# A change to a kernel

A Trainium2 kernel in raw Bass. Each change is traced through the code before it is run; then its result is given, and at the end why.

## The inputs

From the reference program:

~~~python
kernel_name = 'mk_conv_seq_d2_conv_nchw256_8c2a18'
~~~

The reference program's inputs, by name, type and shape:

~~~text
x: float32 [4, 256, 56, 56]
L0_conv_w1: float32 [128, 256]
L0_conv_b1: float32 [128]
L0_conv_g1: float32 [128]
L0_conv_be1: float32 [128]
L0_conv_w2: float32 [128, 4, 3, 3]
L0_conv_b2: float32 [128]
L0_conv_g2: float32 [128]
L0_conv_be2: float32 [128]
L0_conv_w3: float32 [32, 256, 4]
L0_conv_b3: float32 [32, 256]
L0_conv_g3: float32 [32, 256]
L0_conv_be3: float32 [32, 256]
L0_conv_g4: float32 [256]
L0_conv_be4: float32 [256]
L1_conv_Wq: float32 [256, 256]
L1_conv_Wk: float32 [256, 256]
L1_conv_Wv: float32 [256, 256]
L1_conv_gamma: float32 [1]
~~~

## The kernel

This version passes the check below. Parts that the changes do not touch are left out, as marked.

~~~python
import concourse.bass as bass
from concourse import mybir
F32 = mybir.dt.float32
F32R = mybir.dt.float32r
ALU = mybir.AluOpType
ACT = mybir.ActivationFunctionType
AX = mybir.AxisListType
PART = 128
BATCH, CIN, IMG = 4, 256, 56
HALVES = CIN // PART
PIX = IMG * IMG
PATHS, HDIM = 32, 4
ROWS = 8
CHUNK = ROWS * IMG
NCH = PIX // CHUNK
NALL = BATCH * NCH
TOTAL = BATCH * PIX
PADW = IMG + 2
TAPS = 9
EPS = 1e-5
BN6 = 6
BLOCKS = 4
BPATHS = PATHS // BLOCKS
BROWS = PART // BLOCKS
KROWS = 3 * BROWS + 2
PAIRRING = 4
N_ACT = 12
BY_ACT = [(2 * k + 1) * PATHS // (2 * N_ACT) for k in range(N_ACT)]
N_DVE = PATHS - N_ACT
ACTRING = 4
FINISH_AFTER = (4, 5)
MT = [PART] * 23 + [96, 96]
NMT = len(MT)
MOFF = [sum(MT[:i]) for i in range(NMT)]
QSUB = CHUNK // 4
SRING = 4
PRING = 3
LAG = 3
AT_SPREAD, AT_SCALE, AT_ADD, AT_RESIDUAL = 4, 8, 12, 20
ONE = 1
PIECE = 2 * CHUNK
PIECES = [PIECE, PIECE, PIECE, CHUNK]
UNITS = sum(2 * (w // CHUNK) for w in PIECES) + NMT
USLACK = 3
def conv_attention_kernel(nc, x, w1, b1, g1, be1, w2, b2, g2, be2, w3, b3, g3, be3, g4, be4,
                          wq, wk, wv, gamma, out):
    x_v = x.rearrange("b (k p) h w -> b p k (h w)", p=PART)
    s_spill = nc.dram_tensor("s_spill", (PART, HALVES, TOTAL), F32, kind="Internal").ap()
    base = (nc.sbuf_base + 31) // 32 * 32
    cursor = [base]
    def place(name, shape, dtype=F32, at=None):
        size = 4
        for n in shape[1:]:
            size *= n
        offset = cursor[0] if at is None else at
        if at is None:
            cursor[0] += (size + 31) // 32 * 32
        return nc.alloc_sbuf_tensor_at(name, list(shape), dtype, offset=offset)
    ident = place("ident", [PART, PART])
    ones = place("ones", [PART, PART])
    groups = place("groups", [PART, PART])
# ... lines 62 to 67 left out
    def c1(name, n=1):
        if name not in col:
            col[name] = (sum(w for _, w in col.values()), n)
            assert sum(w for _, w in col.values()) <= 64
        at, w = col[name]
        return vec[:, at:at + w]
# ... lines 74 to 84 left out
    bufs_at = cursor[0]
# ... lines 86 to 102 left out
    taps_lo = place("taps_lo", [PART, TAPS, PART], F32R)
    l0_end = cursor[0]
    w1_n = place("w1_n", [PART, CIN], at=pad_at[1])
    w2_n = place("w2_n", [PART, HDIM * TAPS], at=pad_at[1] + 1024)
    w3_n = place("w3_n", [PART, HALVES, PATHS * HDIM], at=pad_at[1] + 2048)
    wq_n = place("wq_n", [PART, HALVES, CIN], at=pad_at[1] + 4096)
    wk_n = place("wk_n", [PART, HALVES, CIN], at=pad_at[1] + 6144)
    wv_n = place("wv_n", [PART, HALVES, CIN], at=pad_at[1] + 8192)
    wide = HALVES * CHUNK * 4
    path_w = place("path_w", [KROWS, PATHS, CIN], F32R, at=l0_base)
    staged = [[place(f"staged{i}_{g}", [KROWS, CHUNK], F32R,
                     at=l0_base + PATHS * CIN * 4 + (i * BLOCKS + g) * CHUNK * 4)
               for g in range(BLOCKS)] for i in range(2)]
    bufs = [place(f"buf{i}", [PART, HALVES, CHUNK], at=bufs_at + i * wide)
            for i in range(6 + ACTRING)]
    assert bufs_at + len(bufs) * wide <= l0_end
    dve_sum, s_out, pool_sum = (bufs[i:i + 2] for i in (0, 2, 4))
    act_out = bufs[6:]
    x_again = [place(f"x_again{i}", [PART, HALVES, CHUNK], at=spare[i]) for i in range(2)]
    cursor[0] = l0_base
    t_hi = place("t_hi", [PART, HALVES, PIX], F32R)
    t_lo = place("t_lo", [PART, HALVES, PIX], F32R)
    v_hi = place("v_hi", [PART, NMT, CIN], F32R)
    v_lo = place("v_lo", [PART, NMT, CIN], F32R)
    scores_at = cursor[0]
    scores = place("scores", [PART, NMT, CHUNK])
    p_f = place("p_f", [PART, PRING, CHUNK])
# ... lines 130 to 143 left out
    l1_end = cursor[0]
    assert max(l0_end, l1_end) <= nc.sbuf_usable_end, (l0_end, l1_end, nc.sbuf_usable_end)
    xp_f = [place(f"xp_f{i}", [PART, HALVES, PIECE], at=scores_at + i * 3 * HALVES * PIECE * 4)
            for i in range(2)]
    xp_hi = [place(f"xp_hi{i}", [PART, HALVES, PIECE], F32R,
                   at=scores_at + (i * 3 + 1) * HALVES * PIECE * 4) for i in range(2)]
    xp_lo = [place(f"xp_lo{i}", [PART, HALVES, PIECE], F32R,
                   at=scores_at + (i * 3 + 2) * HALVES * PIECE * 4) for i in range(2)]
    ps = nc.alloc_psum_tensor("ps", [PART, 8, 512], F32)
    BANK_O, BANK_MAX, BANK_SUM = 4, 6, 7
    def sem(name):
        return nc.alloc_semaphore(name)
    zero = tmp[5][:, 0:PART]
    def y2t_slot(b):
        return y2_t[:, b % 2]
    def bank(n, width, parts):
        return ps[:, n, 0:width].rearrange("p (k n) -> p k n", k=parts)
    setup_parts = [(3, bank(5, 2 * CIN, 2), at_hi[:, :, :], at_lo[:, :, :]),
                   (4, bank(6, 2 * CIN, 2), wv_hi[:, :, :], wv_lo[:, :, :])]
    for n, t in enumerate(range(0, TAPS, 4)):
        w = min(4, TAPS - t)
        setup_parts.append((6 + n, bank(2 + n, w * PART, w), taps_hi[:, t:t + w],
                            taps_lo[:, t:t + w]))
    def proj_units():
        units = []
        for q, w in enumerate(PIECES):
            xh, xl = xp_hi[q % 2], xp_lo[q % 2]
            for c in range(w // CHUNK):
# ... lines 172 to 190 left out
    def ps_unit(at, unit):
        rows, width = unit[2].shape[0], unit[2].shape[-1]
        return ps[0:rows, at % SRING, 0:width]
    taps_made = sem("taps_made")
    zero_made = sem("zero_made")
    gram_free = sem("gram_free")
# ... lines 197 to 227 left out
    path_w_ready = sem("path_w_ready")
    path_rows_copied = sem("path_rows_copied")
    bias_ready = sem("bias_ready")
    ones_rows = sem("ones_rows")
    staged_in = [sem(f"staged_in{i}") for i in range(2)]
    x_again_in = [sem(f"x_again_in{i}") for i in range(2)]
    z_done = sem("z_done")
    dve_read = sem("dve_read")
    act_read = sem("act_read")
    pool_added = sem("pool_added")
    dve_added = sem("dve_added")
    s_ready = sem("s_ready")
    s_stats = sem("s_stats")
    s_stored = [sem(f"s_stored{i}") for i in range(2)]
    bn4_ready = sem("bn4_ready")
    xp_loaded = [sem(f"xp_loaded{i}") for i in range(2)]
    xp_normed = sem("xp_normed")
    xp_hi_done = sem("xp_hi_done")
    xp_split = sem("xp_split")
# ... lines 247 to 267 left out
    pv_done = sem("pv_done")
    l_done = sem("l_done")
# ... lines 270 to 276 left out
    N_WEIGHTS = 30
    def chunk_of(b, j):
        return y_raw[:, b, bass.ds(j * CHUNK, CHUNK)]
    def padded(t, b, row, rows, left):
        return t[:, b, bass.ds(row, rows), left:left + IMG]
    def xq_slot(t, i):
        return t[:, bass.ds(i, 1)].rearrange("p o k n -> p (o k) n")
    def out_at(b, j):
        return out.rearrange("b (k p) h w -> p k b (h w)", p=PART)[
            :, :, bass.ds(b, 1), bass.ds(j * CHUNK, CHUNK)].rearrange("p k o n -> p k (o n)")
    with nc.Block() as block:
        @block.sync
        def _(sp):
            for free in (out_stored, s_stored[0], s_stored[1]):
                sp.sem_inc(free, 16)
            def weight(dst, src):
                sp.dma_start(dst, src).then_inc(weights_loaded, 16)
            def column(v):
                return v.rearrange("(p o) -> p o", o=1)
# ... lines 296 to 314 left out
            for t, w in ((g3_b, g3), (be3_b, be3), (b3_b, b3)):
                for h in range(HDIM):
                    weight(t[h:PART:HDIM, :], w)
            weight(gamma_row[:, :], gamma.rearrange("(p o) -> p o", o=1))
            with sp.Fori(1, NCH) as j:
                for b in range(BATCH):
                    sp.wait_ge(conv1_done, j * BATCH + b - BATCH + 1)
                    sp.dma_start(x_ring[:, b], x_v[b][:, :, bass.ds(j * CHUNK, CHUNK)])\
                      .then_inc(x_loaded[b], 16)
            sp.wait_ge(path_w_ready, 1)
            sp.dma_start(path_w[BROWS:2 * BROWS].bitcast(F32), path_w[0:BROWS].bitcast(F32))\
             .then_inc(path_rows_copied, 16)
            sp.wait_ge(bias_ready, 1)
            for r, t in ((0, bias_hi), (1, bias_lo)):
                row = 3 * BROWS + r
                sp.dma_start(path_w[row:row + 1, :, :].bitcast(F32), t[0:PART:HDIM, :].bitcast(F32))\
                  .then_inc(path_rows_copied, 16)
            def load_chunk(j, b):
                i = b % 2
                for g in range(BLOCKS):
                    rows = slice(g * BROWS, (g + 1) * BROWS)
                    for r, t in ((0, y2_hi), (1, y2_lo), (2, y2_hi)):
                        sp.dma_start(staged[i][g][r * BROWS:(r + 1) * BROWS, :].bitcast(F32),
                                     t[rows, b, bass.ds(j * CHUNK, CHUNK)].bitcast(F32))\
                          .then_inc(staged_in[i], 16)
                sp.dma_start(x_again[i][:, :, :], x_v[b][:, :, bass.ds(j * CHUNK, CHUNK)])\
                  .then_inc(x_again_in[i], 16)
            sp.wait_ge(y2_split, NALL)
            sp.wait_ge(gram_done, 1)
            sp.wait_ge(ones_rows, 2 * BLOCKS)
            load_chunk(0, 0)
            load_chunk(0, 1)
            def finish(j, b, following):
                sp.wait_ge(s_ready, 2 + j * BATCH + b + 1)
                sp.dma_start(s_spill[:, :, bass.ds(b * PIX + j * CHUNK, CHUNK)],
                             s_out[b % 2][:, :, :]).then_inc(s_stored[b % 2], 16)
                if following:
                    load_chunk(*following)
# ... lines 353 to 364 left out
            def store_out(b, j):
                sp.wait_ge(out_added, ONE + b * NCH + j + 1)
                sp.dma_start(out_at(b, j), o_buf[:, :, :]).then_inc(out_stored, 16)
            def load_for_stage(g):
                sp.wait_ge(xq_split, g + 1)
                sp.wait_ge(xq_loaded, g * 16 + 32)
                n = (g + 2) % NALL
                sp.dma_start(xq_slot(xq_f, g % 2),
                             s_spill[:, :, bass.ds(n * CHUNK, CHUNK)]).then_inc(xq_loaded, 16)
            def load_residual(g):
                sp.wait_ge(out_added, ONE + g)
                sp.dma_start(x_res[:, :, :], s_spill[:, :, bass.ds(g * CHUNK, CHUNK)])\
                  .then_inc(xr_loaded, 16)
            def batch(b, first):
                sp.wait_ge(sub_done, ONE + b * NCH * NMT)
                for q, w in enumerate(PIECES):
                    if q == 2 and not first:
                        store_out(b - 1, NCH - 1)
                    if q >= 2:
                        sp.wait_ge(xp_split, b * len(PIECES) + q - 1)
                    sp.dma_start(xp_f[q % 2][:, :, 0:w],
                                 s_spill[:, :, bass.ds(b * PIX + q * PIECE, w)])\
# ... lines 387 to 400 left out
        def _(pool):
            for free, n in ((pool_added, ACTRING), (sum_added, ONE), (out_added, ONE)):
                pool.sem_inc(free, n)
            pool.memset(ident[:, :], 0.0).then_inc(consts_made, 1)
            pool.memset(ones[:, :], 1.0).then_inc(consts_made, 1)
            pool.memset(groups[:, :], 1.0).then_inc(consts_made, 1)
            pool.wait_ge(consts_made, 3)
            pool.affine_select(out=ident[:, :], in_=ident[:, :], compare_op=ALU.not_equal, fill=1.0,
                               base=0, pattern=[[-1, PART]], channel_multiplier=1)\
                .then_inc(consts_made, 1)
            grid = groups[:, :].rearrange("p (a h) -> p a h", h=HDIM)
            pool.affine_select(out=grid, in_=grid, compare_op=ALU.is_ge, fill=0.0, base=0,
                               pattern=[[-HDIM, PATHS], [0, HDIM]], channel_multiplier=1)\
                .then_inc(consts_made, 1)
            pool.wait_ge(consts_made, 5)
            pool.affine_select(out=grid, in_=grid, compare_op=ALU.is_ge, fill=0.0, base=HDIM - 1,
                               pattern=[[HDIM, PATHS], [0, HDIM]], channel_multiplier=-1)\
                .then_inc(consts_made, 1)
            pool.memset(y1_hi[:, :, :, :].bitcast(F32), 0.0).then_inc(pad_zeroed, 1)
            pool.wait_ge(setup_done, 1)
            pool.memset(y1_lo[:, :, :, :].bitcast(F32), 0.0).then_inc(pad_zeroed, 1)
            pool.wait_ge(gram_done, 1)
            for i in range(2):
                for g in range(BLOCKS):
                    pool.memset(staged[i][g][3 * BROWS:KROWS, :].bitcast(F32), 1.0).then_inc(ones_rows, 1)
            with pool.Fori(0, NCH) as j:
                for b in range(BATCH):
                    i, n = b % 2, j * BATCH + b
                    pool.wait_ge(s_ready, n + 1)
                    for k in range(1, N_ACT):
                        pool.wait_ge(act_read, (n + 1) * N_ACT + k + 1)
                        if k > 1:
                            pool.wait_ge(pool_added, ACTRING + n * (N_ACT - 1) + k - 1)
                        pool.tensor_tensor(pool_sum[i][:, :, :],
                                           act_out[(b * N_ACT + k) % ACTRING][:, :, :],
                                           (act_out[b * N_ACT % ACTRING] if k == 1
                                            else pool_sum[i])[:, :, :],
                                           ALU.add).then_inc(pool_added, 1)
            def add_residual(g):
                pool.wait_ge(o_scaled, (g + 1) * HALVES)
                pool.wait_ge(xr_normed, g * HALVES + HALVES)
                pool.tensor_tensor(o_buf[:, :, :], o_buf[:, :, :], x_res[:, :, :], ALU.add)\
                    .then_inc(out_added, 1)
            def stage(g, late):
                for i in range(1, NMT):
                    m = MT[i]
                    if i == 1:
                        pool.wait_ge(l_done, ONE + g)
                    pool.wait_ge(exp_done, g * NMT + i + 1)
                    if i > 1:
                        pool.wait_ge(sum_added, ONE + g * (NMT - 1) + i - 1)
                    pool.tensor_tensor(p_sum[0:m, :], p_f[0:m, i % PRING],
                                       (p_f[0:m, 0] if i == 1 else p_sum[0:m, :]), ALU.add)\
# ... lines 454 to 462 left out
        def _(act):
            A = act.activation
            def root(k):
                act.wait_ge(var_ready, k + 1)
# ... lines 467 to 469 left out
            for count, src, hi, _ in setup_parts:
                act.wait_ge(setup_mm, count)
                A(hi, src, ACT.Copy).then_inc(setup_hi, 1)
            with act.Fori(0, NCH) as j:
                for b in range(BATCH):
# ... lines 475 to 493 left out
            with act.Fori(0, NCH) as j:
                for b in range(BATCH):
                    A(chunk_of(b, j), chunk_of(b, j), ACT.Relu, bias=c1("bias2"), scale=c1("scale2"))\
                        .then_inc(y2_act, 1)
            act.wait_ge(y2_mean, 1)
            with act.Fori(0, NCH) as j:
                for b in range(BATCH):
                    act.wait_ge(y2_turned, j * BATCH + b + 1)
                    A(y2_c[:, b], chunk_of(b, j), ACT.Identity, bias=c1("neg_mean2"))\
                        .then_inc(y2_centred, 1)
            root(2)
            A(tmp[2][:, :], tmp[1][:, :], ACT.Sqrt).then_inc(sd_ready, 1)
            act.wait_ge(cov_ready, 1)
            with act.Fori(0, NCH) as j:
                for b in range(BATCH):
                    n = j * BATCH + b
                    for k, p in enumerate(BY_ACT):
                        act.wait_ge(z_done, n * PATHS + p + 1)
                        if k == ACTRING:
                            act.wait_ge(pool_added, ACTRING + n * (N_ACT - 1) + 1)
                        elif k > ACTRING:
                            act.wait_ge(pool_added, ACTRING + n * (N_ACT - 1) + k - ACTRING)
                        else:
                            act.wait_ge(pool_added, n * (N_ACT - 1) + k + 1)
                        s = 2 * (p % PAIRRING)
                        A(act_out[(b * N_ACT + k) % ACTRING][:, :, :], ps[:, s:s + 2, 0:CHUNK],
                          ACT.Relu).then_inc(act_read, 1)
            for k in range(HALVES):
                root(3 + k)
                A(c1(f"sd4_{k}"), c1(f"var4_{k}"), ACT.Sqrt).then_inc(sd_ready, 1)
            act.wait_ge(bn4_ready, 1)
            with act.Fori(0, BATCH) as b:
                units = proj_units()
                at = 0
                for q, w in enumerate(PIECES):
                    act.wait_ge(xp_loaded[q % 2], b * 32 + (q // 2 + 1) * 16)
                    for k in range(HALVES):
# ... lines 531 to 541 left out
                def evac_out(g):
                    act.wait_ge(pv_done, ONE + (g + 1) * NMT)
                    act.wait_ge(out_stored, 16 + g * 16)
                    for k in range(HALVES):
                        A(o_buf[:, k], ps[:, BANK_O + k, 0:CHUNK], ACT.Copy).then_inc(o_evac, 1)
                def evac(n, i, free):
                    m = MT[i]
                    act.wait_ge(qk_done, n * NMT + i + 1)
                    act.wait_ge(sub_done, ONE + free)
                    A(scores[0:m, i], ps[0:m, i % SRING, 0:CHUNK], ACT.Copy).then_inc(s_evac, 1)
                def stage(g, ahead):
                    for i in range(NMT):
# ... lines 554 to 559 left out
                        if i == 0 or i >= PRING:
                            act.wait_ge(pv_done, ONE + g * NMT + (i - PRING + 1 if i else 0))
                        A(p_hi[0:m, i % PRING], p_f[0:m, i % PRING], ACT.Copy).then_inc(hi_done, 1)
                        if i == AT_RESIDUAL:
# ... lines 564 to 575 left out
        def _(dve):
            chain = [0]
            def link(ins):
                chain[0] += 1
                ins.then_inc(dve_step, 1)
                dve.wait_ge(dve_step, chain[0])
            def copy(dst, src):
                return dve.tensor_copy(dst, src)
            for free, n in ((y1_split, BATCH), (y2_t_ready, BATCH), (dve_read, N_DVE),
# ... lines 585 to 603 left out
            for k, (_, src, hi, lo) in enumerate(setup_parts):
                dve.wait_ge(setup_hi, k + 1)
                dve.tensor_tensor(lo, src, hi.bitcast(F32), ALU.subtract).then_inc(dve_step, 1)
                chain[0] += 1
            dve.wait_ge(dve_step, chain[0])
            dve.sem_inc(setup_done, 1)
            def per_chunk_stats(stored, seeded, counted):
                with dve.Fori(0, NCH) as j:
                    for b in range(BATCH):
                        dve.wait_ge(stored, j * BATCH + b + 1 + seeded)
                        dve.bn_stats(stats_at(0, j * BATCH + b), chunk_of(b, j)).then_inc(counted, 1)
            def stats_at(k, n):
                return stats[:, k, bass.ds(n, 1)].rearrange("p o s -> p (o s)")
            def bn_coefs(k, stats_k, g, be, scale, bias, var, sd, nth, mv):
                link(dve.bn_aggr(mv, stats_k))
                link(dve.tensor_scalar(var, mv[:, 1:2], EPS, None, ALU.add))
                dve.sem_inc(var_ready, 1)
                dve.wait_ge(sd_ready, nth + 1)
                link(dve.reciprocal(sd, sd))
                link(dve.tensor_tensor(scale, g, sd, ALU.mult))
                link(dve.tensor_tensor(c1("mean_scale"), mv[:, 0:1], scale, ALU.mult))
                link(dve.tensor_tensor(bias, be, c1("mean_scale"), ALU.subtract))
# ... lines 626 to 632 left out
            with dve.Fori(0, NCH) as j:
                for b in range(BATCH):
                    dve.wait_ge(y1_act, j * BATCH + b + 1)
                    src = y1_f[:, b].rearrange("p (r c) -> p r c", c=IMG)
                    copy(padded(y1_hi, b, j * ROWS + 1, ROWS, 1), src).then_inc(y1_hi_done, 1)
                    dve.wait_ge(y1_hi_done, j * BATCH + b + 1)
                    dve.tensor_tensor(padded(y1_lo, b, j * ROWS + 1, ROWS, 1), src,
# ... lines 640 to 655 left out
            with dve.Fori(0, NCH) as j:
                for b in range(BATCH):
# ... lines 658 to 660 left out
                    dve.wait_ge(y2_turned, BATCH + n + 1)
                    dve.wait_ge(gram_free, n + 1)
                    copy(y2t_slot(b), ps[0:QSUB, b, :]).then_inc(y2_t_ready, 1)
                    dve.wait_ge(y2_hi_done, n + 1)
# ... lines 665 to 681 left out
            dve.wait_ge(sd_ready, 3)
            link(dve.reciprocal(tmp[1][:, :], tmp[2][:, :]))
            link(dve.tensor_tensor(tmp[2][:, :], tmp[1][:, :], g3_b[:, :], ALU.mult))
            link(dve.tensor_tensor(tmp[3][:, :], w3_t[:, :], tmp[2][:, :], ALU.mult))
            link(copy(ws_hi[:, :], tmp[3][:, :]))
            link(dve.tensor_tensor(ws_lo[:, :], tmp[3][:, :], ws_hi[:, :].bitcast(F32),
                                   ALU.subtract))
            link(dve.tensor_tensor(tmp[4][:, :], tmp[5][:, :], tmp[2][:, :], ALU.mult))
            link(dve.tensor_tensor(tmp[5][:, :], tmp[4][:, :], be3_b[:, :], ALU.add))
            link(copy(bias_hi[:, :], tmp[5][:, :]))
            link(dve.tensor_tensor(bias_lo[:, :], tmp[5][:, :], bias_hi[:, :].bitcast(F32),
                                   ALU.subtract))
            dve.sem_inc(bias_ready, 1)
            for r, t in ((0, ws_hi), (2, ws_lo)):
                for g in range(BLOCKS):
                    rows = slice(g * BROWS, (g + 1) * BROWS)
                    link(dve.tensor_tensor(
                        path_w[r * BROWS:(r + 1) * BROWS, g * BPATHS:(g + 1) * BPATHS, :],
                        t[rows, :].bitcast(F32).unsqueeze(1)
                        .to_broadcast([BROWS, BPATHS, CIN]),
                        groups[rows, g * BROWS:(g + 1) * BROWS:HDIM].unsqueeze(2)
                        .to_broadcast([BROWS, BPATHS, CIN]), ALU.mult))
                if r == 0:
                    dve.sem_inc(path_w_ready, 1)
            dve.sem_inc(path_w_ready, 1)
            by_dve = [p for p in range(PATHS) if p not in BY_ACT]
            def paths_of(j, b, previous):
                n = j * BATCH + b
                dve.wait_ge(x_again_in[b % 2], (j * 2 + b // 2 + 1) * 16)
                for k, p in enumerate(by_dve):
                    dve.wait_ge(z_done, n * PATHS + p + 1)
                    s, acc = 2 * (p % PAIRRING), dve_sum[k % 2][:, :, :]
                    z = ps[:, s:s + 2, 0:CHUNK]
                    if k < 2:
                        dve.wait_ge(dve_added, ONE + n)
                    else:
                        dve.wait_ge(dve_read, (n + 1) * N_DVE + k - 1)
                    if k == 1:
                        dve.tensor_scalar(acc, z, 0.0, None, ALU.max).then_inc(dve_read, 1)
                    else:
                        dve.scalar_tensor_tensor(
                            acc, z, 0.0, x_again[b % 2][:, :, :] if k == 0 else acc,
                            ALU.max, ALU.add).then_inc(dve_read, 1)
                    if previous and k in FINISH_AFTER:
                        finish(*previous, FINISH_AFTER.index(k))
                dve.wait_ge(dve_read, (n + 2) * N_DVE)
                dve.wait_ge(s_stored[b % 2], 16 + (j * 2 + b // 2) * 16)
                dve.tensor_tensor(s_out[b % 2][:, :, :], dve_sum[0][:, :, :],
                                  dve_sum[1][:, :, :], ALU.add).then_inc(dve_added, 1)
            def finish(j, b, step):
                n, i = j * BATCH + b, b % 2
                if step == 0:
                    dve.wait_ge(dve_added, ONE + n + 1)
                    dve.wait_ge(pool_added, ACTRING + (n + 1) * (N_ACT - 1))
                    dve.tensor_tensor(s_out[i][:, :, :], s_out[i][:, :, :],
                                      pool_sum[i][:, :, :], ALU.add).then_inc(s_ready, 1)
                else:
                    dve.wait_ge(s_ready, 2 + n + 1)
                    for k in range(HALVES):
                        dve.bn_stats(stats_at(k, n), s_out[i][:, k]).then_inc(s_stats, 1)
            paths_of(0, 0, None)
            with dve.Fori(0, NCH - 1) as j:
                for b in range(1, BATCH):
# ... lines 745 to 757 left out
            def prep(g, slot):
                dve.wait_ge(xq_loaded, g * 16 + 16)
                for k in range(HALVES):
                    dve.tensor_scalar(slot(xq_f)[:, k], slot(xq_f)[:, k],
                                      c1("scale4", 2)[:, k:k + 1], c1("bias4", 2)[:, k:k + 1],
                                      ALU.mult, ALU.add).then_inc(xq_step, 1)
                dve.wait_ge(xq_step, g * 3 + 2)
                copy(slot(xq_hi), slot(xq_f)).then_inc(xq_step, 1)
                dve.wait_ge(xq_step, g * 3 + 3)
                dve.tensor_tensor(slot(xq_lo), slot(xq_f), slot(xq_hi).bitcast(F32), ALU.subtract)\
                    .then_inc(xq_split, 1)
            prep(0, lambda t: t[:, 0])
            prep(1, lambda t: t[:, 1])
            with dve.Fori(0, BATCH) as b:
                units = proj_units()
                at = 0
                def lows(q, at):
                    for u in (u for u in units if u[0] == q):
                        dve.wait_ge(proj_hi, b * UNITS + at + 1)
                        dve.tensor_tensor(u[3], ps_unit(at, u), u[2].bitcast(F32), ALU.subtract)\
                            .then_inc(proj_lo, 1)
                        at += 1
                    return at
                for q, w in enumerate(PIECES):
                    n = b * len(PIECES) + q
                    dve.wait_ge(xp_normed, n * HALVES + HALVES)
                    if q >= 2:
                        dve.wait_ge(proj_done, b * UNITS + sum(u[0] <= q - 2 for u in units))
                    i = q % 2
                    copy(xp_hi[i][:, :, 0:w], xp_f[i][:, :, 0:w]).then_inc(xp_hi_done, 1)
# ... lines 788 to 794 left out
                def running_max(n, i):
                    if i == 0:
                        return
                    m = MT[i]
                    dve.wait_ge(s_evac, ONE + n * NMT + i + 1)
                    if i > 1:
                        dve.wait_ge(max_done, n * (NMT - 1) + i - 1)
                    dve.tensor_tensor(row_max[0:m, :], scores[0:m, i],
                                      scores[0:m, 0] if i == 1 else row_max[0:m, :], ALU.max)\
                        .then_inc(max_done, 1)
                def low(g, i):
                    m = MT[i]
                    dve.wait_ge(hi_done, g * NMT + i + 1)
                    dve.tensor_tensor(p_lo[0:m, i % PRING], p_f[0:m, i % PRING],
                                      p_hi[0:m, i % PRING].bitcast(F32), ALU.subtract)\
                        .then_inc(lo_done, 1)
                def spread(values, out):
                    return dve.tensor_tensor(
                        out[:, :, :],
                        ident[0:QSUB, 0:QSUB].unsqueeze(1).to_broadcast([QSUB, 4, QSUB]),
                        values[:, :].unsqueeze(2).to_broadcast([QSUB, 4, QSUB]), ALU.mult)
                def maxima(g):
                    dve.wait_ge(max_turned, g + 1)
                    dve.tensor_reduce(max_q[:, :],
                                      ps[0:QSUB, BANK_MAX, :].rearrange("p (a n) -> p a n", a=4),
                                      AX.X, ALU.max).then_inc(maxq_done, 1)
                    dve.wait_ge(maxq_done, g + 1)
                    spread(max_q, diag).then_inc(diag_done, 1)
                def inverses(g):
                    dve.wait_ge(l_done, ONE + g + 1)
                    dve.reciprocal(inv_q[:, :], ps[0:QSUB, BANK_SUM, 0:4]).then_inc(inv_step, 1)
                    dve.wait_ge(inv_step, 2 * g + 1)
                    dve.tensor_scalar(inv_q[:, :], inv_q[:, :], c1("gamma")[0:QSUB], None,
                                      ALU.mult).then_inc(inv_step, 1)
                    dve.wait_ge(inv_step, 2 * g + 2)
                    spread(inv_q, inv_diag).then_inc(inv_diag_done, 1)
                def scale_out(g):
                    dve.wait_ge(inv_spread, g + 1)
                    for k in range(HALVES):
                        dve.wait_ge(o_evac, ONE + g * HALVES + k + 1)
                        dve.tensor_tensor(o_buf[:, k], o_buf[:, k], ps[:, BANK_SUM, 0:CHUNK],
                                          ALU.mult).then_inc(o_scaled, 1)
                def stage(g, ahead, late):
                    dve.wait_ge(maxb_done, g + 1)
# ... lines 839 to 866 left out
                with dve.Fori(1, NCH - 1) as j:
                    stage(b * NCH + j, True, True)
                stage(b * NCH + NCH - 1, False, True)
                scale_out(b * NCH + NCH - 1)
        @block.tensor
        def _(pe):
            def mm(out, lhsT, rhs, start=True, stop=True):
                return nc.tensor.matmul(out, lhsT, rhs, start=start, stop=stop)
            def products(out, pairs, first=True, last=True):
                for n, (lhsT, rhs) in enumerate(pairs):
                    ins = mm(out, lhsT, rhs, start=first and n == 0,
                             stop=last and n == len(pairs) - 1)
                return ins
            for free, n in ((gram_free, 2), (pv_done, ONE), (l_done, ONE)):
                pe.sem_inc(free, n)
            pe.wait_ge(consts_made, 6)
            pe.wait_ge(weights_loaded, 16 * N_WEIGHTS)
            for k in range(HALVES):
                ins = nc.tensor.transpose(ps[:, 0, k * PART:(k + 1) * PART],
                                          w1_n[:, k * PART:(k + 1) * PART], ident[:, :])
            ins.then_inc(setup_mm, 1)
            for k in range(HALVES):
                ins = nc.tensor.transpose(ps[:, 1, k * PART:(k + 1) * PART], w3_n[:, k, :],
                                          ident[:, :])
            ins.then_inc(setup_mm, 1)
            for k in range(HALVES):
                for q in range(HALVES):
                    ins = mm(ps[:, 5, k * CIN:(k + 1) * CIN], wk_n[:, q, k * PART:(k + 1) * PART],
                             wq_n[:, q, :], start=q == 0, stop=q == HALVES - 1)
            ins.then_inc(setup_mm, 1)
            for k in range(HALVES):
                for q in range(HALVES):
                    at = k * CIN + q * PART
                    ins = nc.tensor.transpose(ps[:, 6, at:at + PART],
                                              wv_n[:, q, k * PART:(k + 1) * PART], ident[:, :])
            ins.then_inc(setup_mm, 1)
            mm(ps[:, 7, 0:1], ones[0:1, :], gamma_row[:, :]).then_inc(setup_mm, 1)
            pe.wait_ge(taps_made, 1)
            for t in range(TAPS):
                ins = nc.tensor.transpose(ps[:, 2 + t // 4, (t % 4) * PART:(t % 4 + 1) * PART],
                                          taps_f[:, t, :], ident[:, :])
                if t % 4 == 3 or t == TAPS - 1:
                    ins.then_inc(setup_mm, 1)
            pe.wait_ge(setup_done, 1)
            with pe.Fori(0, NCH) as j:
# ... lines 912 to 916 left out
            def conv2(j, b, rows_ready):
                pe.wait_ge(y1_split, BATCH + rows_ready)
                pe.wait_ge(y2_stored, j * BATCH + b + 1)
                pairs = []
                for t in range(TAPS):
                    dy, dx = divmod(t, 3)
                    hi = padded(y1_hi, b, j * ROWS + dy, ROWS, dx)
                    lo = padded(y1_lo, b, j * ROWS + dy, ROWS, dx)
                    pairs += [(taps_hi[:, t], hi), (taps_hi[:, t], lo), (taps_lo[:, t], hi)]
                out = ps[:, b, 0:CHUNK].rearrange("p (r c) -> p r c", c=IMG)
                products(out, pairs).then_inc(conv2_done, 1)
# ... lines 928 to 935 left out
            with pe.Fori(0, NCH) as j:
                def turn(b):
                    pe.wait_ge(y2_centred, j * BATCH + b + 1)
                    pe.wait_ge(y2_t_ready, j * BATCH + b + 1)
                    for q in range(4):
                        ins = nc.tensor.transpose(ps[0:QSUB, b, q * PART:(q + 1) * PART],
                                                  y2_c[:, b, q * QSUB:(q + 1) * QSUB], ident[:, :])
                    ins.then_inc(y2_turned, 1)
                def gram_of(b):
                    pe.wait_ge(y2_t_ready, BATCH + j * BATCH + b + 1)
                    for q in range(4):
                        piece = y2t_slot(b)[:, q * PART:(q + 1) * PART]
                        ins = mm(gram, piece, piece, start=False, stop=False)
                    ins.then_inc(gram_free, 1)
                turn(0)
                for b in range(1, BATCH):
                    turn(b)
                    gram_of(b - 1)
                gram_of(BATCH - 1)
            mm(gram, zero, zero, start=False, stop=True).then_inc(gram_done, 1)
            pe.wait_ge(cov_ready, 1)
            mm(ps[:, 5, 0:CIN], tmp[0][:, 0:PART], w3_t[:, :]).then_inc(wcov_done, 1)
            mm(ps[:, 7, 0:CIN], groups[:, :], tmp[3][:, :])
            pe.wait_ge(cov_ready, 2)
            mm(ps[:, 6, 0:CIN], groups[:, :], tmp[1][:, :]).then_inc(wcov_done, 1)
            pe.wait_ge(path_w_ready, 2)
            pe.wait_ge(path_rows_copied, 48)
            with pe.Fori(0, NCH) as j:
                for b in range(BATCH):
                    n = j * BATCH + b
                    pe.wait_ge(staged_in[b % 2], (j * 2 + b // 2 + 1) * 16 * 3 * BLOCKS)
                    for p in range(PATHS):
                        last = (p - PAIRRING) % PATHS
                        round_ = n if p < PAIRRING else n + 1
                        if last in BY_ACT:
                            pe.wait_ge(act_read, round_ * N_ACT + BY_ACT.index(last) + 1)
                        else:
                            done = sum(q not in BY_ACT for q in range(last + 1))
                            pe.wait_ge(dve_read, round_ * N_DVE + done)
                        s = 2 * (p % PAIRRING)
                        for k in range(HALVES):
                            ins = mm(ps[:, s + k, 0:CHUNK], path_w[:, p, k * PART:(k + 1) * PART],
                                     staged[b % 2][p // BPATHS][:, :])
                        ins.then_inc(z_done, 1)
            with pe.Fori(0, BATCH) as b:
                pe.wait_ge(s_evac, ONE + b * NCH * NMT)
                for at, u in enumerate(proj_units()):
                    q = u[0]
                    pe.wait_ge(xp_split, b * len(PIECES) + q + 1)
                    pe.wait_ge(proj_lo, b * UNITS + at + 1)
                    products(ps_unit(at, u), u[1]).then_inc(proj_done, 1)
                pe.wait_ge(proj_lo, b * UNITS + UNITS + USLACK)
# ... lines 988 to 1000 left out
                def pv(g, i):
# ... lines 1002 to 1005 left out
                    for k in range(HALVES):
                        c = slice(k * PART, (k + 1) * PART)
                        ins = products(ps[:, BANK_O + k, 0:CHUNK],
# ... lines 1009 to 1011 left out
                                       first=i == 0, last=i == NMT - 1)
                    ins.then_inc(pv_done, 1)
                def turn_max(n):
                    pe.wait_ge(max_done, n * (NMT - 1) + NMT - 1)
                    pe.wait_ge(maxb_ready, ONE + n)
                    for q in range(4):
                        ins = nc.tensor.transpose(
                            ps[0:QSUB, BANK_MAX, q * PART:(q + 1) * PART],
                            row_max[:, q * QSUB:(q + 1) * QSUB], ident[:, :])
                    ins.then_inc(max_turned, 1)
                def spread_max(g):
                    pe.wait_ge(diag_done, g + 1)
                    mm(ps[:, BANK_MAX, 0:CHUNK], ones[0:QSUB, :],
                       diag[:, :, :].rearrange("p a n -> p (a n)")).then_inc(maxb_done, 1)
                def sum_up(g):
                    pe.wait_ge(sum_added, ONE + g * (NMT - 1) + NMT - 1)
                    pe.wait_ge(out_added, ONE + g)
                    for q in range(4):
                        ins = mm(ps[0:QSUB, BANK_SUM, q:q + 1],
                                 p_sum[:, q * QSUB:(q + 1) * QSUB], ones[:, 0:1])
                    ins.then_inc(l_done, 1)
                def spread_inverses(g):
                    pe.wait_ge(inv_diag_done, g + 1)
                    mm(ps[:, BANK_SUM, 0:CHUNK], ones[0:QSUB, :],
                       inv_diag[:, :, :].rearrange("p a n -> p (a n)")).then_inc(inv_spread, 1)
                def stage(g, ahead, late):
                    spread_max(g)
                    for i in range(NMT + LAG):
                        if ahead and i < NMT:
                            qk(g + 1, i)
                        if ahead and i == NMT + LAG - 1:
                            turn_max(g + 1)
                        if i >= LAG:
                            pv(g, i - LAG)
                        if late and i == AT_SPREAD:
                            spread_inverses(g - 1)
                    sum_up(g)
# ... lines 1049 to 1056 left out
_INS = ["x", "L0_conv_w1", "L0_conv_b1", "L0_conv_g1", "L0_conv_be1", "L0_conv_w2", "L0_conv_b2",
        "L0_conv_g2", "L0_conv_be2", "L0_conv_w3", "L0_conv_b3", "L0_conv_g3", "L0_conv_be3",
        "L0_conv_g4", "L0_conv_be4", "L1_conv_Wq", "L1_conv_Wk", "L1_conv_Wv", "L1_conv_gamma"]
def kernel(**inputs):
# ... lines 1061 to 1065 left out
    for name in _INS:
        a = np.ascontiguousarray(inputs[name])
        arrays[f"in_{name}"] = a
        args.append(nc.dram_tensor(f"in_{name}", a.shape, mybir.dt.from_np(a.dtype),
                                   kind="ExternalInput").ap())
    out = nc.dram_tensor("out", inputs["x"].shape, F32, kind="ExternalOutput").ap()
# ... lines 1072 to 1074 left out
~~~

## The check

Each version is built for the chip and then run in the instruction-level simulator with its race detector on. The run must end, and the outputs must be finite and agree with the reference within bounds. A version can fail by a data race, a semaphore race, a deadlock, NaN or inf, wrong values, a read of memory that it has not written, or a refusal by the build. The simulator fills memory that was never written with NaN and refuses most reads of bytes that still belong to an earlier tile.

## Change 1, to the kernel above

~~~diff
--- before.py
+++ after.py
@@ -24,11 +24,24 @@
 BROWS = PART // BLOCKS
 KROWS = 3 * BROWS + 2
 PAIRRING = 4
-N_ACT = 12
-BY_ACT = [(2 * k + 1) * PATHS // (2 * N_ACT) for k in range(N_ACT)]
-N_DVE = PATHS - N_ACT
-ACTRING = 4
+QUAD = 4
+QROWS = PART // QUAD
+ORDER = "PDSDPDSDPDSDPDSDPQSDPDSDPDSDPDSDPQ"
+SLOTS = len(ORDER)
+QUADS = ORDER.count("Q")
+QUAD_AT = [(2 * q + 1) * BPATHS for q in range(QUADS)]
+N_DVE = ORDER.count("D") + QUADS
+N_POOL = ORDER.count("P")
+N_ACT = N_POOL + QUADS * QUAD
+assert SLOTS == N_DVE + N_ACT == PATHS + QUADS and ORDER.count("S") == QUADS * QUAD
+ACTRING = 2
 FINISH_AFTER = (4, 5)
+by_quads = iter([(q, part) for q in QUAD_AT for part in range(QUAD)])
+by_paths = iter([p for p in range(PATHS) if not any(q <= p < q + QUAD for q in QUAD_AT)])
+FILL = {u: next(by_quads) if who == "S" else (next(by_paths), None)
+        for u, who in enumerate(ORDER) if who != "Q"}
+def nth(u, readers):
+    return sum(who in readers for who in ORDER[:u])
 MT = [PART] * 23 + [96, 96]
 NMT = len(MT)
 MOFF = [sum(MT[:i]) for i in range(NMT)]
@@ -114,10 +127,11 @@
                      at=l0_base + PATHS * CIN * 4 + (i * BLOCKS + g) * CHUNK * 4)
                for g in range(BLOCKS)] for i in range(2)]
     bufs = [place(f"buf{i}", [PART, HALVES, CHUNK], at=bufs_at + i * wide)
-            for i in range(6 + ACTRING)]
-    assert bufs_at + len(bufs) * wide <= l0_end
+            for i in range(6 + ACTRING + QUAD)]
+    assert bufs_at + len(bufs) * wide + QROWS * 4 <= l0_end
     dve_sum, s_out, pool_sum = (bufs[i:i + 2] for i in (0, 2, 4))
-    act_out = bufs[6:]
+    act_out, relu_out = bufs[6:6 + ACTRING], bufs[6 + ACTRING:]
+    sel = place("sel", [PART, QROWS], at=bufs_at + len(bufs) * wide)
     x_again = [place(f"x_again{i}", [PART, HALVES, CHUNK], at=spare[i]) for i in range(2)]
     cursor[0] = l0_base
     t_hi = place("t_hi", [PART, HALVES, PIX], F32R)
@@ -154,6 +168,16 @@
     def sem(name):
         return nc.alloc_semaphore(name)
     zero = tmp[5][:, 0:PART]
+    def slot_of(b, u):
+        return 2 * ((b * SLOTS + u) % PAIRRING)
+    def block_parts(g):
+        p = g * BPATHS
+        return [(p, QUAD, True), (p + QUAD, QUAD, False)] if p in QUAD_AT else [(p, BPATHS, False)]
+    def weights_of(rows, p, n, in_quad):
+        flat = path_w[rows, p:p + n, :].rearrange("r p c -> r (p c)")
+        if in_quad:
+            return flat.rearrange("r (c p x) -> r p c x", p=n, x=QROWS)
+        return flat.rearrange("r (p c x) -> r p c x", p=n, x=QROWS)
     def y2t_slot(b):
         return y2_t[:, b % 2]
     def bank(n, width, parts):
@@ -234,6 +258,8 @@
     z_done = sem("z_done")
     dve_read = sem("dve_read")
     act_read = sem("act_read")
+    sel_made = sem("sel_made")
+    quads_summed = sem("quads_summed")
     pool_added = sem("pool_added")
     dve_added = sem("dve_added")
     s_ready = sem("s_ready")
@@ -326,9 +352,17 @@
              .then_inc(path_rows_copied, 16)
             sp.wait_ge(bias_ready, 1)
             for r, t in ((0, bias_hi), (1, bias_lo)):
-                row = 3 * BROWS + r
-                sp.dma_start(path_w[row:row + 1, :, :].bitcast(F32), t[0:PART:HDIM, :].bitcast(F32))\
-                  .then_inc(path_rows_copied, 16)
+                row = slice(3 * BROWS + r, 3 * BROWS + r + 1)
+                for g in range(BLOCKS):
+                    for p, n, in_quad in block_parts(g):
+                        for q, m in [(p + i, 1) for i in range(n)] if in_quad else [(p, n)]:
+                            dst = weights_of(row, p, n, True)[:, q - p] if in_quad \
+                                else path_w[row, p:p + n, :]
+                            src = t[q * HDIM:(q + m) * HDIM:HDIM, :]
+                            if in_quad:
+                                src = src.rearrange("p (c x) -> p c x", x=QROWS)
+                            sp.dma_start(dst.bitcast(F32), src.bitcast(F32))\
+                              .then_inc(path_rows_copied, 16)
             def load_chunk(j, b):
                 i = b % 2
                 for g in range(BLOCKS):
@@ -427,13 +461,14 @@
                 for b in range(BATCH):
                     i, n = b % 2, j * BATCH + b
                     pool.wait_ge(s_ready, n + 1)
-                    for k in range(1, N_ACT):
-                        pool.wait_ge(act_read, (n + 1) * N_ACT + k + 1)
+                    for k in range(1, N_POOL):
+                        u = [v for v in range(SLOTS) if ORDER[v] == "P"][k]
+                        pool.wait_ge(act_read, (n + 1) * N_ACT + nth(u, "PS") + 1)
                         if k > 1:
-                            pool.wait_ge(pool_added, ACTRING + n * (N_ACT - 1) + k - 1)
+                            pool.wait_ge(pool_added, ACTRING + n * (N_POOL - 1) + k - 1)
                         pool.tensor_tensor(pool_sum[i][:, :, :],
-                                           act_out[(b * N_ACT + k) % ACTRING][:, :, :],
-                                           (act_out[b * N_ACT % ACTRING] if k == 1
+                                           act_out[(b * N_POOL + k) % ACTRING][:, :, :],
+                                           (act_out[b * N_POOL % ACTRING] if k == 1
                                             else pool_sum[i])[:, :, :],
                                            ALU.add).then_inc(pool_added, 1)
             def add_residual(g):
@@ -507,17 +542,21 @@
             with act.Fori(0, NCH) as j:
                 for b in range(BATCH):
                     n = j * BATCH + b
-                    for k, p in enumerate(BY_ACT):
-                        act.wait_ge(z_done, n * PATHS + p + 1)
-                        if k == ACTRING:
-                            act.wait_ge(pool_added, ACTRING + n * (N_ACT - 1) + 1)
-                        elif k > ACTRING:
-                            act.wait_ge(pool_added, ACTRING + n * (N_ACT - 1) + k - ACTRING)
+                    for u in (u for u in range(SLOTS) if ORDER[u] in "PS"):
+                        act.wait_ge(z_done, n * SLOTS + u + 1)
+                        k = nth(u, ORDER[u])
+                        if ORDER[u] == "S":
+                            act.wait_ge(quads_summed, n * 2 * QUADS + k // 2 + 1)
+                            dst = relu_out[k % QUAD]
                         else:
-                            act.wait_ge(pool_added, n * (N_ACT - 1) + k + 1)
-                        s = 2 * (p % PAIRRING)
-                        A(act_out[(b * N_ACT + k) % ACTRING][:, :, :], ps[:, s:s + 2, 0:CHUNK],
-                          ACT.Relu).then_inc(act_read, 1)
+                            if k >= ACTRING:
+                                act.wait_ge(pool_added, ACTRING + n * (N_POOL - 1)
+                                            + max(1, k - ACTRING))
+                            else:
+                                act.wait_ge(pool_added, n * (N_POOL - 1) + k + 1)
+                            dst = act_out[(b * N_POOL + k) % ACTRING]
+                        s = slot_of(b, u)
+                        A(dst[:, :, :], ps[:, s:s + 2, 0:CHUNK], ACT.Relu).then_inc(act_read, 1)
             for k in range(HALVES):
                 root(3 + k)
                 A(c1(f"sd4_{k}"), c1(f"var4_{k}"), ACT.Sqrt).then_inc(sd_ready, 1)
@@ -692,25 +731,29 @@
             link(dve.tensor_tensor(bias_lo[:, :], tmp[5][:, :], bias_hi[:, :].bitcast(F32),
                                    ALU.subtract))
             dve.sem_inc(bias_ready, 1)
+            dve.tensor_reduce(sel[:, :], ident[:, :].rearrange("p (q c) -> p c q", c=QROWS), AX.X,
+                              ALU.add).then_inc(sel_made, 1)
             for r, t in ((0, ws_hi), (2, ws_lo)):
                 for g in range(BLOCKS):
                     rows = slice(g * BROWS, (g + 1) * BROWS)
-                    link(dve.tensor_tensor(
-                        path_w[r * BROWS:(r + 1) * BROWS, g * BPATHS:(g + 1) * BPATHS, :],
-                        t[rows, :].bitcast(F32).unsqueeze(1)
-                        .to_broadcast([BROWS, BPATHS, CIN]),
-                        groups[rows, g * BROWS:(g + 1) * BROWS:HDIM].unsqueeze(2)
-                        .to_broadcast([BROWS, BPATHS, CIN]), ALU.mult))
+                    for p, n, in_quad in block_parts(g):
+                        shape = [BROWS, n, CIN // QROWS, QROWS]
+                        link(dve.tensor_tensor(
+                            weights_of(slice(r * BROWS, (r + 1) * BROWS), p, n, in_quad),
+                            t[rows, :].bitcast(F32).rearrange("r (c x) -> r c x", x=QROWS)
+                            .unsqueeze(1).to_broadcast(shape),
+                            groups[rows, p * HDIM:(p + n) * HDIM:HDIM].unsqueeze(2).unsqueeze(3)
+                            .to_broadcast(shape), ALU.mult))
                 if r == 0:
                     dve.sem_inc(path_w_ready, 1)
             dve.sem_inc(path_w_ready, 1)
-            by_dve = [p for p in range(PATHS) if p not in BY_ACT]
+            by_dve = [u for u in range(SLOTS) if ORDER[u] in "DQ"]
             def paths_of(j, b, previous):
                 n = j * BATCH + b
                 dve.wait_ge(x_again_in[b % 2], (j * 2 + b // 2 + 1) * 16)
-                for k, p in enumerate(by_dve):
-                    dve.wait_ge(z_done, n * PATHS + p + 1)
-                    s, acc = 2 * (p % PAIRRING), dve_sum[k % 2][:, :, :]
+                for k, u in enumerate(by_dve):
+                    dve.wait_ge(z_done, n * SLOTS + u + 1)
+                    s, acc = slot_of(b, u), dve_sum[k % 2][:, :, :]
                     z = ps[:, s:s + 2, 0:CHUNK]
                     if k < 2:
                         dve.wait_ge(dve_added, ONE + n)
@@ -732,7 +775,7 @@
                 n, i = j * BATCH + b, b % 2
                 if step == 0:
                     dve.wait_ge(dve_added, ONE + n + 1)
-                    dve.wait_ge(pool_added, ACTRING + (n + 1) * (N_ACT - 1))
+                    dve.wait_ge(pool_added, ACTRING + (n + 1) * (N_POOL - 1))
                     dve.tensor_tensor(s_out[i][:, :, :], s_out[i][:, :, :],
                                       pool_sum[i][:, :, :], ALU.add).then_inc(s_ready, 1)
                 else:
@@ -877,7 +920,7 @@
                     ins = mm(out, lhsT, rhs, start=first and n == 0,
                              stop=last and n == len(pairs) - 1)
                 return ins
-            for free, n in ((gram_free, 2), (pv_done, ONE), (l_done, ONE)):
+            for free, n in ((gram_free, 2), (quads_summed, 2), (pv_done, ONE), (l_done, ONE)):
                 pe.sem_inc(free, n)
             pe.wait_ge(consts_made, 6)
             pe.wait_ge(weights_loaded, 16 * N_WEIGHTS)
@@ -959,23 +1002,42 @@
             pe.wait_ge(cov_ready, 2)
             mm(ps[:, 6, 0:CIN], groups[:, :], tmp[1][:, :]).then_inc(wcov_done, 1)
             pe.wait_ge(path_w_ready, 2)
-            pe.wait_ge(path_rows_copied, 48)
+            pe.wait_ge(path_rows_copied, 16 * (1 + 2 * (BLOCKS + QUADS * QUAD)))
+            pe.wait_ge(sel_made, 1)
+            def sum_quad(n, u, s):
+                last_part = [v for v in range(u) if ORDER[v] == "S"][-1]
+                pe.wait_ge(act_read, (n + 1) * N_ACT + nth(last_part, "PS") + 1)
+                for half in range(HALVES):
+                    for c in range(QUAD):
+                        ins = mm(ps[c * QROWS:(c + 1) * QROWS, s + half, 0:CHUNK], sel[:, :],
+                                 relu_out[2 * half + c // 2][:, c % 2])
+                    ins.then_inc(quads_summed, 1)
+                return ins
             with pe.Fori(0, NCH) as j:
                 for b in range(BATCH):
                     n = j * BATCH + b
                     pe.wait_ge(staged_in[b % 2], (j * 2 + b // 2 + 1) * 16 * 3 * BLOCKS)
-                    for p in range(PATHS):
-                        last = (p - PAIRRING) % PATHS
-                        round_ = n if p < PAIRRING else n + 1
-                        if last in BY_ACT:
-                            pe.wait_ge(act_read, round_ * N_ACT + BY_ACT.index(last) + 1)
+                    for u, who in enumerate(ORDER):
+                        last = (u - PAIRRING) % SLOTS
+                        round_ = n if u < PAIRRING else n + 1
+                        if ORDER[last] in "DQ":
+                            pe.wait_ge(dve_read, round_ * N_DVE + nth(last, "DQ") + 1)
                         else:
-                            done = sum(q not in BY_ACT for q in range(last + 1))
-                            pe.wait_ge(dve_read, round_ * N_DVE + done)
-                        s = 2 * (p % PAIRRING)
+                            pe.wait_ge(act_read, round_ * N_ACT + nth(last, "PS") + 1)
+                        s = slot_of(b, u)
+                        if who == "Q":
+                            sum_quad(n, u, s)
+                            pe.sem_inc(z_done, 1)
+                            continue
+                        p, part = FILL[u]
                         for k in range(HALVES):
-                            ins = mm(ps[:, s + k, 0:CHUNK], path_w[:, p, k * PART:(k + 1) * PART],
-                                     staged[b % 2][p // BPATHS][:, :])
+                            if who == "S":
+                                at = (2 * part + k) * PART
+                                w = path_w[:, p:p + QUAD, :].rearrange("r p c -> r (p c)")[
+                                    :, at:at + PART]
+                            else:
+                                w = path_w[:, p, k * PART:(k + 1) * PART]
+                            ins = mm(ps[:, s + k, 0:CHUNK], w, staged[b % 2][p // BPATHS][:, :])
                         ins.then_inc(z_done, 1)
             with pe.Fori(0, BATCH) as b:
                 pe.wait_ge(s_evac, ONE + b * NCH * NMT)
~~~

### Trace

1. The hunks, in order.
 - Constants: `BY_ACT` gives way to `ORDER`, with 34 slots. `ACTRING` goes from 4 to 2. `FILL` and `nth` are new.
 - Buffers: `bufs` grows from 10 to 12. `relu_out` has 4 and `sel` is [128, 32].
 - Helpers: `slot_of`, `block_parts`, `weights_of`.
 - Semaphores: `sel_made`, `quads_summed`.
 - SP: the bias rows of `path_w` are copied in pieces.
 - Pool: the adds run over `N_POOL`.
 - ACT: Relu goes to `act_out` or `relu_out`.
 - DVE: writes `sel`, writes `path_w` by block parts, and its paths follow `by_dve` slots.
 - PE: seeds `quads_summed`, waits on the new counts, and adds `sum_quad` with a `z_done` increment.

2. Counts. `ORDER` has P at 0, 4, ..., 32 (9), S at 2, 6, ..., 30 (8), Q at 17 and 33, and D in the other 15 slots. So N_POOL=9, N_ACT=17, N_DVE=17, and the total is 34. `QUAD_AT` is [8, 24]. Paths outside the quads number 24 = 9+15, so `by_paths` has exactly enough entries, and `by_quads` gives 8 for 8 S slots.

3. Space. `wide` is 3584 bytes, so the growth is 7168+128 bytes inside the L0 span, and the assert guards it. `l0_end` depends on lines left out, so no total can be formed. What `sel` and buffers 10 and 11 overlay is likewise left out; no claim is made.

4. Weight layout. For a quad, `"r (c p x) -> r p c x"` puts channel group c of path p at column c*128+p*32+x. An S slot takes columns `(2 * part + k) * PART`, which is group c=2*part+k, with partition p*32+x. In `sum_quad`, `relu_out[2 * half + c // 2][:, c % 2]` is group 4*half+c, written to partitions 32c..32c+31 of bank s+half. That is the channel placement that `s_out` needs. `sel[p, x]` sums `ident` over q, so it is 1 where p%32==x; the matmul sums four paths per channel. The values are right.

5. Are the operands legal? The DVE weight product has partition plus free dims [n, 8, 32], three free dims. `sel` and `relu_out` are both F32, K=128, M=32, and outputs start at partitions 0, 32, 64, 96, each a column tile. `start=True` clears bits per bank and quadrant, and the four c values lie in different quadrants. No conflict.

6. Bias DMAs. Blocks 0 and 2 give one DMA; blocks 1 and 3 give four plus one. That is 12 per row and 24 for two rows, plus the row copy: 25*16=400. `16 * (1 + 2 * (BLOCKS + QUADS * QUAD))` is 16*(1+24)=400. The quad source becomes [1, 8, 32], matching the destination. Agreed.

7. `act_out` ring. Nine per chunk over 2 slots, and 4*9=36 is even, so the index is stable over j. Chunk n, k=0 reuses the slot of k=7 in chunk n-1, whose add makes `pool_added` 2+8(n-1)+7=8n+1; the wait is `n * (N_POOL - 1) + k + 1`=8n+1. For k=2 the wait is 2+8n+1, the add that reads k=0. For k=8 it is 2+8n+6, the add of k=6. Closed.

8. `relu_out` ring. `quads_summed` starts at 2. S with k=4 overwrites `relu_out[0]` and waits for 3, the first half of the first quad. k=6 waits for 4. In chunk 1, k=0 waits for 5, the first half of quad two, and so on to 4 per chunk. Those increments ride on matmuls, which complete in order. Closed.

9. PSUM ring. `slot_of` gives 2*((34b+u)%4), and 136%4=0, so it carries over j. The writer of u waits for the reader of u-4. For u=0, last=30 and the round is n: `act_read` at n*17+nth(30)+1, the previous chunk. For u=17, last=13, a D: `dve_read` (n+1)*17+7. Slot reuse is guarded. Lines 585 to 603, with some seeds, are partly left out.

10. Deadlock? At u=17 PE waits for ACT's S at 14, whose `z_done` is already issued and whose `quads_summed` need is 2, the seed. At u=33 it waits for S at 30, which needs count 4, made by the first quad. Pool needs `s_ready` n+1, seeded by 2. Nothing cyclic.

11. DVE's accumulation: slots alternate by k%2, `dve_read` waits (n+1)*17+k-1, and the final wait is (n+2)*17. With 17 readers, both accumulators are covered. Closed.

12. How is Q announced? The lines are `sum_quad(n, u, s)` then `pe.sem_inc(z_done, 1)` then `continue`. In `sum_quad` the matmuls only carry `ins.then_inc(quads_summed, 1)`. The DVE reader waits for `z_done` at n*34+18 and then reads `ps[:, s:s + 2, 0:CHUNK]`. Does that count imply that the eight matmuls have finished? The Trainium skill's page on PSUM says that a sequencer-only increment waits for earlier instructions to be dispatched, not completed, and calls this exact pattern unsafe; it puts the increment on the producing matmul, or on a drain. `sem_inc` is a standalone increment.

13. Is there another wait that covers it? PE has none between the last matmul and the increment; elsewhere `dve.sem_inc(setup_done, 1)` follows `dve.wait_ge(dve_step, chain[0])`, which this place lacks. DVE does not wait on `quads_summed`; only ACT does. `dve_read` and `dve_added` concern DVE itself. For n=0, u=17, s=slot_of(0, 17)=2: the matmuls write banks 2 and 3 for 448 fp32 columns, eight times, while DVE may begin reading those banks as soon as the 18th increment is in. Nothing orders the pair.

14. A second consequence: the P path at u=16 may be unfinished when the standalone increment fires, since PE's wait covers only S at 14. ACT's wait for 17 could then be met by Q's increment in place of the matmul's own. This is a semaphore race as well, but it depends on u=16 still being in flight, whereas step 13 holds for every Q.

15. Weighing. Layout, counts and rings hold. The fault is the `z_done` increment outside the matmul: DVE's read of banks 2 and 3 is unordered with PE's writes, at the first Q in the first chunk. The semaphore race of step 14 has the same source and ranks second. The forecast is a data race in PSUM; the remaining chance is that `sem_inc` on PE is treated as completing in order.

Verdict before the run: it fails with a data race (chance of passing: 22 in 100).

### Result

The version failed with a semaphore race.

~~~text
SemaphoreRace: PE (I-6752) increments semaphore 145:z_done from 17 to 18 and is not ordered after DVE (I-3537)'s wait for it >= 16, which can be met by PE (I-6734) (incremented it to 16) and also by this update: on hardware the wait may pass after either.
~~~

## Trying a fix

Steps 12 and 14 found it: I-6752 is the Q slot's `pe.sem_inc(z_done, 1)`, raising 17 to 18, while I-6734 is u=15's matmul and I-3537 its DVE wait for 16. The last quad matmul must carry the increment; ACT's later `z_done` waits then cover `quads_summed`.

~~~diff
--- before.py
+++ after.py
@@ -260,5 +260,4 @@
     act_read = sem("act_read")
     sel_made = sem("sel_made")
-    quads_summed = sem("quads_summed")
     pool_added = sem("pool_added")
     dve_added = sem("dve_added")
@@ -547,5 +546,4 @@
                         k = nth(u, ORDER[u])
                         if ORDER[u] == "S":
-                            act.wait_ge(quads_summed, n * 2 * QUADS + k // 2 + 1)
                             dst = relu_out[k % QUAD]
                         else:
@@ -921,5 +919,5 @@
                              stop=last and n == len(pairs) - 1)
                 return ins
-            for free, n in ((gram_free, 2), (quads_summed, 2), (pv_done, ONE), (l_done, ONE)):
+            for free, n in ((gram_free, 2), (pv_done, ONE), (l_done, ONE)):
                 pe.sem_inc(free, n)
             pe.wait_ge(consts_made, 6)
@@ -1012,5 +1010,4 @@
                         ins = mm(ps[c * QROWS:(c + 1) * QROWS, s + half, 0:CHUNK], sel[:, :],
                                  relu_out[2 * half + c // 2][:, c % 2])
-                    ins.then_inc(quads_summed, 1)
                 return ins
             with pe.Fori(0, NCH) as j:
@@ -1027,6 +1024,5 @@
                         s = slot_of(b, u)
                         if who == "Q":
-                            sum_quad(n, u, s)
-                            pe.sem_inc(z_done, 1)
+                            sum_quad(n, u, s).then_inc(z_done, 1)
                             continue
                         p, part = FILL[u]
~~~

All `z_done` increments now ride on matmuls that complete in order, so count 18 means that the quad is finished. ACT's first reuse of `relu_out`, at u=18, waits for 19, and the next chunk's first S waits beyond the second Q. No count changes. The remaining risk is a hidden fault in what `sel` and the two added buffers overlay, which rests on left-out lines. Chance of passing: 82 in 100.

The patched version passed the check.

The run confirms that the version passes with the increment on the last quad matmul; it was not run on a chip. The patch cures the fault and makes ACT wait for nothing more: `quads_summed` gave ACT a count per half, but the S at u=18 already waited for a `z_done` that PE raises after both halves. The fears about overlaid buffers in left-out lines did not show. No other printed place needs mending.

## Why change 1 failed

The Trainium skill's PSUM page gives the deciding rule: a sequencer-only instruction waits for earlier engine instructions to be dispatched, while an increment attached to a matmul fires on its completion. Before the change each `z_done` increment was attached to a path's second matmul, and matmuls complete in order. By the same page a chip could be harmed too: DVE could read banks that PE is still writing.

The trace in hindsight. Step 12 found the line and step 14 named its effect on the semaphore; step 15 then ranked the effects wrongly.

Step 14 said the semaphore race "depends on u=16 still being in flight, whereas step 13 holds for every Q". By the skill page step 13's early read likewise needs matmuls still in flight, so this does not rank one above the other. The checker also did not need the overlap to happen in the run: there the update came after the count had passed 16. It was enough that the standalone update could meet a wait that did not count it, and is ordered neither after that wait nor after the increments that the wait counted.

Step 14 also looked only at ACT's wait for 17. The wait that the message names is DVE's at u=15. `last = (u - PAIRRING) % SLOTS` gives 13 for u=17 and `sum_quad` waits for the S at 14, so the numbers of steps 9 and 10 showed that no wait by PE covers u=15.

Step 13's early read by DVE stands by the skill page, though no run reported it. The patched version lacks it, because the count that DVE waits for now comes from the last quad matmul.

To carry over. When an engine that signals through increments on its engine instructions gains a standalone `sem_inc` on the same semaphore, check every earlier wait on that semaphore, not only the new reader's: unless the loose increment is ordered after the wait, or after the increments that the wait counts, it can stand in for one still in flight. Here that was what the check reported, not the early read that the increment also allows.
